# A change to a kernel

A Trainium2 kernel in raw Bass. Each change is traced through the code before it is run; then its result is given, and at the end why.

## The inputs

From the reference program:

~~~python
kernel_name = 'mk_rec_standalone_d1_rec_r8_ec5f32'
_drawn_inputs = setup_inputs
def setup_inputs(seed: int=0):
    np.random.seed(seed)
    _w = jnp.asarray
    def _rec_inputs():
        import jax
        import jax.numpy as jnp
        _rk = jax.random.key(seed)
        r_x0 = jax.random.bernoulli(jax.random.fold_in(_rk, 1), 1e-05, (1024, 12500)).astype(jnp.float32)
        r_x1 = jax.random.bernoulli(jax.random.fold_in(_rk, 2), 2e-05, (1024, 6250)).astype(jnp.float32)
        r_x2 = jax.random.bernoulli(jax.random.fold_in(_rk, 3), 5e-05, (1024, 2500)).astype(jnp.float32)
        r_x3 = jax.random.bernoulli(jax.random.fold_in(_rk, 4), 0.0001, (1024, 1250)).astype(jnp.float32)
        r_x4 = jax.random.bernoulli(jax.random.fold_in(_rk, 5), 0.0002, (1024, 625)).astype(jnp.float32)
        r_x5 = jax.random.bernoulli(jax.random.fold_in(_rk, 6), 0.0005, (1024, 250)).astype(jnp.float32)
        r_x6 = jax.random.bernoulli(jax.random.fold_in(_rk, 7), 0.001, (1024, 1000)).astype(jnp.float32)
        r_x7 = jax.random.bernoulli(jax.random.fold_in(_rk, 8), 0.002, (1024, 500)).astype(jnp.float32)
        r_x8 = jax.random.bernoulli(jax.random.fold_in(_rk, 9), 0.005, (1024, 200)).astype(jnp.float32)
        r_x9 = jax.random.bernoulli(jax.random.fold_in(_rk, 10), 0.01, (1024, 100)).astype(jnp.float32)
        return (r_x0, r_x1, r_x2, r_x3, r_x4, r_x5, r_x6, r_x7, r_x8, r_x9)
    r_x0, r_x1, r_x2, r_x3, r_x4, r_x5, r_x6, r_x7, r_x8, r_x9 = _rec_inputs()
    def _L0_rec_setup():
        import jax, jax.numpy as jnp
        import numpy as np
        VOCABS = [12500, 6250, 2500, 1250, 625, 250, 1000, 500, 200, 100]
        BATCH = 1024
        EMB_DIM = 64
        key = jax.random.key(seed)
        inp = {}
        for i, v in enumerate(VOCABS):
            key, k_idx, k_w = jax.random.split(key, 3)
            idx = jax.random.randint(k_idx, (BATCH,), 0, v)
            inp[f'x{i}'] = jax.nn.one_hot(idx, v, dtype=jnp.float32)
            inp[f'w{i}'] = jax.random.normal(k_w, (v, EMB_DIM), dtype=jnp.float32) * 0.05
        return inp
    _L0_rec_all = _L0_rec_setup()
    _L0_rec_in = {k: v for k, v in _L0_rec_all.items() if k in ('w0', 'w1', 'w2', 'w3', 'w4', 'w5', 'w6', 'w7', 'w8', 'w9')}
    del _L0_rec_all
    return {'r_x0': r_x0, 'r_x1': r_x1, 'r_x2': r_x2, 'r_x3': r_x3, 'r_x4': r_x4, 'r_x5': r_x5, 'r_x6': r_x6, 'r_x7': r_x7, 'r_x8': r_x8, 'r_x9': r_x9, 'L0_rec_w0': _L0_rec_in['w0'], 'L0_rec_w1': _L0_rec_in['w1'], 'L0_rec_w2': _L0_rec_in['w2'], 'L0_rec_w3': _L0_rec_in['w3'], 'L0_rec_w4': _L0_rec_in['w4'], 'L0_rec_w5': _L0_rec_in['w5'], 'L0_rec_w6': _L0_rec_in['w6'], 'L0_rec_w7': _L0_rec_in['w7'], 'L0_rec_w8': _L0_rec_in['w8'], 'L0_rec_w9': _L0_rec_in['w9']}
def setup_inputs(seed=0):
    import zlib
    import numpy as np
    out = dict(_drawn_inputs(seed))
    spreads = {}
    factors = {}
    for name, (base, spread) in spreads.items():
        noise = np.random.default_rng([zlib.crc32(name.encode()), seed]).standard_normal(out[name].shape)
        drawn = base * np.exp(spread * noise) if base else spread * noise
        out[name] = jnp.asarray(drawn.astype(out[name].dtype))
    for name, factor in factors.items():
        out[name] = (out[name] * factor).astype(out[name].dtype)
    return out
~~~

## The kernel

This version passes the check below. Lines that stand in the diff are not repeated here, as marked.

~~~python
from contextlib import ExitStack
import concourse.bass as bass
from concourse import mybir
# ... lines 4 to 10 stand in the diff
P = 128
# ... lines 12 to 44 stand in the diff
        self.slot, self.turn = k % SLOTS, k // SLOTS
        self.tail = tile + n == TILES[table]
# ... lines 47 to 55 stand in the diff
            at += n
        for chunk in self.chunks:
            chunk.group = self
# ... lines 59 to 77 stand in the diff
    x_tail = [x[P * (n - 1):P * (n - 1) + rows] for n, rows, x in zip(TILES, TAIL, xs)]
    w_dram = [w.rearrange("(p t) d -> p (t d)", p=P) for w in ws]
    with ExitStack() as ctx:
        def sb(name, shape, dt):
            return ctx.enter_context(nc.sbuf_tensor(name, shape, dt))
        def sem(name):
# ... lines 84 to 124 stand in the diff
        flag_ready = sem("flag_ready")
        stored = sem("stored")
        gx_landed = sem("gx_landed")
        gw_landed = sem("gw_landed")
        gx_ready = sem("gx_ready")
        g_multiplied = sem("g_multiplied")
        g_added = sem("g_added")
# ... lines 132 to 166 stand in the diff
                at = chunk.tile * BATCH
                sp.dma_start(x_of(chunk),
# ... lines 169 to 186 stand in the diff
            odd = sp.value_load(odd_flag[0:1, 0:1], min_val=0, max_val=FLAG_MAX)
            sp.wait_ge(stored, 16 * (NT + 1))
            with sp.If(odd != 0):
                for t in range(NT):
                    base = sum(TILES[:t])
                    def load_tile(i, rows, x):
                        sp.wait_ge(g_multiplied, base + i + 1)
                        sp.dma_start(in_slot(0, BATCH)[0:rows], x).then_inc(gx_landed, 16)
                        sp.dma_start(g_weights[:, 0, :], w_dram[t][:, bass.ds(i * D, D)]
                                     ).then_inc(gw_landed, 16)
                    if TILES[t] > 1:
                        with sp.Fori(0, TILES[t] - 1) as i:
# ... lines 199 to 214 stand in the diff
                    act.wait_ge(x_multiplied, chunk.k - SETS + 1)
                nc.scalar.activation(
# ... lines 217 to 318 stand in the diff
                for t in range(NT):
                    base = sum(TILES[:t])
                    def multiply_tile(i, rows):
                        pe.wait_ge(gx_landed, 16 * (base + i + 1))
                        pe.wait_ge(gw_landed, 16 * (base + i + 1))
                        pe.wait_ge(gx_ready, 2 * (base + i + 1))
                        for b in range(NB):
                            block_b = slice(b * P, (b + 1) * P)
                            nc.tensor.matmul(sums[:, b, 0:D], in_slot(0, BATCH)[0:rows, block_b],
                                             g_weights[0:rows, 0, :], start=True, stop=True,
                                             skip_group_check=True)
                            last = nc.tensor.matmul(sums[:, b, D:2 * D],
                                                    in_slot(1, BATCH)[0:rows, block_b],
                                                    g_weights[0:rows, 1, :], start=False, stop=True,
                                                    skip_group_check=True)
                        last.then_inc(g_multiplied, 1)
                    if TILES[t] > 1:
                        with pe.Fori(0, TILES[t] - 1) as i:
                            multiply_tile(i, P)
                    multiply_tile(TILES[t] - 1, TAIL[t])
# ... lines 339 to 347 stand in the diff
                    dve.wait_ge(ones_counted, chunk.k - 1)
                nc.vector.tensor_scalar(
# ... lines 350 to 400 stand in the diff
            odd = dve.value_load(odd_flag[0:1, 0:1], min_val=0, max_val=FLAG_MAX)
            with dve.If(odd != 0):
                steps = [0]
                def g_link(ins):
# ... lines 405 to 419 stand in the diff
                        dve.wait_ge(gw_landed, 16 * (base + i + 1))
                        x, w = in_slot(0, BATCH)[0:rows], g_weights[:, 0, :]
                        nc.vector.tensor_tensor(in_slot(1, BATCH)[0:rows], x, x, ALU.mult
                                                ).then_inc(gx_ready, 1)
# ... lines 424 to 438 stand in the diff
    import concourse.bacc as _bacc
    from concourse.bass_utils import run_bass_kernel_spmd as _run
    nc = _bacc.Bacc("TRN2", target_bir_lowering=False, num_devices=1)
    arrays, xs, ws = {}, [], []
    for i, (tiles, rows) in enumerate(zip(TILES, TAIL)):
        x, w = _np.asarray(inputs[f"r_x{i}"]), _np.asarray(inputs[f"L0_rec_w{i}"])
        full = P * (tiles - 1)
        x = _np.pad(x.T, ((0, full + rows - VOCABS[i]), (0, 0)))
        w = _np.pad(w, ((0, full + P - VOCABS[i]), (0, 0)))
        w = _np.concatenate([w[:full].reshape(P, tiles - 1, D), w[full:].reshape(P, 1, D)], 1)
        for name, a, aps in ((f"in_x{i}_dram", x, xs), (f"in_w{i}_dram", w.reshape(P * tiles, D), ws)):
            a = _np.ascontiguousarray(a)
            arrays[name] = a
            aps.append(nc.dram_tensor(name, a.shape, F32, kind="ExternalInput").ap())
    out = nc.dram_tensor("out_0_dram", (NT + 1, P, NB, D), F32, kind="ExternalOutput").ap()
    rec_kernel(nc, xs, ws, out)
    r = _run(nc, [arrays], core_ids=[0])
    got = r.results[0]["out_0_dram"]
    return _np.ascontiguousarray(got.transpose(2, 1, 0, 3).reshape(BATCH, (NT + 1) * D))
~~~

## The check

Each version is built for the chip and then run in the instruction-level simulator with its race detector on. The run must end, and the outputs must be finite and agree with the reference within bounds. A version can fail by a data race, a semaphore race, a deadlock, NaN or inf, wrong values, a read of memory that it has not written, or a refusal by the build. The simulator fills memory that was never written with NaN and refuses most reads of bytes that still belong to an earlier tile.

## Change 1, to the kernel above

~~~diff
--- before.py
+++ after.py
@@ -4,7 +4,7 @@
 ALU = mybir.AluOpType
 ACT = mybir.ActivationFunctionType
 F32 = mybir.dt.float32
-BF16 = mybir.dt.bfloat16
+F32R = mybir.dt.float32r
 U32 = mybir.dt.uint32
 U8 = mybir.dt.uint8
 I32 = mybir.dt.int32
@@ -12,33 +12,34 @@
 D = 64
 BATCH = 1024
 NB = BATCH // P
-PARTS = 6
-PD = PARTS * D
+HALF = BATCH // 2
 VOCABS = [12500, 6250, 2500, 1250, 625, 250, 1000, 500, 200, 100]
 NT = len(VOCABS)
 TILES = [-(-v // P) for v in VOCABS]
 TAIL = [-(-(v - P * (tiles - 1)) // 16) * 16 for v, tiles in zip(VOCABS, TILES)]
 FULL = [2, 2, 2, 2]
-ROUNDS = [
-    [(8, [[1, 1]]), (6, [[2, 2, 2, 1, 1]]), (4, [[2, 2, 1]]), (9, [[1]]), (5, [[1, 1]])],
-    [(3, [[2, 2, 2], [2, 1, 1]])],
-    [(2, [FULL, [2, 2, 2], [2, 2, 1, 1]])],
-    [(1, [FULL] * 6 + [[1]])],
-    [(0, [FULL] * 12 + [[1, 1]])],
-    [(7, [[2, 1, 1]])],
+ORDER = [
+    (8, [[1, 1]]),
+    (9, [[1]]),
+    (5, [[1, 1]]),
+    (4, [[2, 2, 1]]),
+    (7, [[2, 1, 1]]),
+    (3, [[2, 2, 2], [2, 1, 1]]),
+    (2, [FULL, [2, 2, 2], [2, 2, 1, 1]]),
+    (1, [FULL] * 6 + [[1]]),
+    (0, [FULL] * 12 + [[1, 1]]),
+    (6, [[2, 2, 2, 1, 1]]),
 ]
-LAST_ROUND = len(ROUNDS) - 1
-ORDER = [t for one in ROUNDS for t, _ in one]
-LAST = ORDER[-1]
-FIRSTS = len(ROUNDS[0])
-Q_PLACE = FIRSTS + 1
-PLACE = {t: n + 1 + (n >= FIRSTS) for n, t in enumerate(ORDER)}
+LAST = ORDER[-1][0]
 CHUNK = max(FULL)
 GROUP = sum(FULL)
 SLOTS = 8
-BUFFERS = 4
-LEAD = 2
-SETS = 6
+SETS = 5
+WHOLES = 3
+PAIRS = 4
+AHEAD = 3
+COPY_AFTER, TURN_AFTER, ADD_AFTER = 2, 3, 5
+PROBE = 1.0 + 2.0 ** -20
 class Chunk:
     def __init__(self, k, table, tile, n, at):
         self.k, self.table, self.tile, self.n, self.at = k, table, tile, n, at
@@ -47,9 +48,9 @@
         self.rows = TAIL[table] if self.tail else P
         self.group = None
 class Group:
-    def __init__(self, g, round_, table, tile, sizes, k):
-        self.g, self.round, self.table, self.tile = g, round_, table, tile
-        self.tiles, self.buffer, self.turn = sum(sizes), g % BUFFERS, g // BUFFERS
+    def __init__(self, g, place, table, tile, sizes, k):
+        self.g, self.place, self.table, self.tile = g, place, table, tile
+        self.tiles, self.whole, self.turn, self.pair = sum(sizes), g % WHOLES, g // WHOLES, g % PAIRS
         self.chunks, at = [], 0
         for n in sizes:
             self.chunks.append(Chunk(k + len(self.chunks), table, tile + at, n, at))
@@ -59,19 +60,21 @@
         self.end = k + len(sizes)
 def plan():
     groups, k = [], 0
-    for n, one in enumerate(ROUNDS):
-        for table, lists in one:
-            tile = 0
-            for sizes in lists:
-                groups.append(Group(len(groups), n, table, tile, sizes, k))
-                k, tile = groups[-1].end, tile + sum(sizes)
-            assert tile == TILES[table] and lists[-1][-1] == 1
+    for n, (table, lists) in enumerate(ORDER):
+        tile = 0
+        for sizes in lists:
+            groups.append(Group(len(groups), n, table, tile, sizes, k))
+            k, tile = groups[-1].end, tile + sum(sizes)
+        assert tile == TILES[table] and lists[-1][-1] == 1
     return groups
 GROUPS = plan()
 CHUNKS = [chunk for group in GROUPS for chunk in group.chunks]
 NGROUPS, NCHUNKS = len(GROUPS), len(CHUNKS)
-BEGINS = [min(c.k for g in GROUPS if g.round == n for c in g.chunks) for n in range(len(ROUNDS))] + [NCHUNKS]
+BEGIN = [min(g.chunks[0].k for g in GROUPS if g.place == n) for n in range(NT)]
+END = [max(g.end for g in GROUPS if g.place == n) for n in range(NT)]
 FLAG_MAX = P * NCHUNKS * CHUNK * BATCH
+def due(k, after):
+    return [n for n in range(NT - 1) if min(END[n] - 1 + after, NCHUNKS - 1) == k]
 def rec_kernel(nc, xs, ws, out):
     x_dram = [x[0:P * (n - 1)].rearrange("(p t) b -> p (t b)", p=P) if n > 1 else None
               for n, x in zip(TILES, xs)]
@@ -84,41 +87,41 @@
             return ctx.enter_context(nc.semaphore(name))
         sums = ctx.enter_context(nc.psum_tensor("sums", [P, NB, 512], F32))
         x_ring = sb("x_ring", [P, SLOTS * CHUNK * BATCH], F32)
-        pieces = [sb(f"pieces{i}", [P, 3, 2, GROUP, D], F32) for i in range(BUFFERS)]
+        is_set = [sb(f"is_set{i}", [P, CHUNK * BATCH], F32R) for i in range(SETS)]
         is_one = [sb(f"is_one{i}", [P, CHUNK * BATCH], U8) for i in range(2)]
-        is_set = [sb(f"is_set{i}", [P, CHUNK * BATCH], BF16) for i in range(SETS)]
         one_counts = sb("one_counts", [P, NCHUNKS], F32)
         set_counts = sb("set_counts", [P, NCHUNKS], F32)
-        odd_counts = sb("odd_counts", [P, NCHUNKS], F32)
+        odd_counts = sb("odd_counts", [P, NCHUNKS + 1], F32)
         odd_total = sb("odd_total", [P, 1], F32)
         odd_flag = sb("odd_flag", [1, 1], I32)
-        ones = sb("ones", [P, 1], F32)
-        stages = [sb(f"stage{i}", [P, NB, PD], F32) for i in range(2)]
-        low_sum = sb("low_sum", [P, NB, D], F32)
-        q_low = sb("q_low", [P, NB, D], F32)
-        q_round = sb("q_round", [P, NB, D], F32)
-        emb_sum = sb("emb_sum", [P, NB, D], F32)
-        results = sb("results", [P, NT + 2, NB, D], F32)
-        q_total = results[:, Q_PLACE, :, :]
+        ones = sb("ones", [P, P], F32)
+        identity = sb("identity", [P, P], F32)
+        probe = sb("probe", [P, 1], F32)
+        probe_high = sb("probe_high", [P, 1], F32R)
+        whole = [sb(f"whole{i}", [P, 2, GROUP, D], F32) for i in range(WHOLES)]
+        high = [sb(f"high{i}", [P, GROUP, 2 * D], F32R) for i in range(PAIRS)]
+        low = [sb(f"low{i}", [P, GROUP, 2 * D], F32R) for i in range(PAIRS)]
+        turned = [sb(f"turned{i}", [P, BATCH], F32) for i in range(2)]
+        total = sb("total", [P, NB, 2, D], F32)
+        results = sb("results", [P, NT + 1, NB, D], F32)
         g_weights = sb("g_weights", [P, 2, D], F32)
-        w_landed = [sem(f"w_landed{i}") for i in range(BUFFERS)]
+        w_landed = [sem(f"w_landed{i}") for i in range(WHOLES)]
         x_landed = [sem(f"x_landed{s}") for s in range(SLOTS)]
         x_multiplied = sem("x_multiplied")
         ones_counted = sem("ones_counted")
         set_counted = sem("set_counted")
         squared = sem("squared")
-        rest_ready = sem("rest_ready")
-        pieces_ready = sem("pieces_ready")
+        high_ready = sem("high_ready")
+        probe_ready = sem("probe_ready")
+        parts_ready = sem("parts_ready")
         constants = sem("constants")
-        bank_summed = sem("bank_summed")
-        bank_copied = sem("bank_copied")
-        combined = sem("combined")
-        q_combined = sem("q_combined")
+        unit_ready = sem("unit_ready")
+        sums_copied = sem("sums_copied")
+        sums_turned = sem("sums_turned")
+        emb_copied = sem("emb_copied")
         added = sem("added")
-        q_added = sem("q_added")
-        half_read = sem("half_read")
+        squared_sum = sem("squared_sum")
         fm_ready = sem("fm_ready")
-        last_emb = sem("last_emb")
         odd_compared = sem("odd_compared")
         odd_ready = sem("odd_ready")
         odd_summed = sem("odd_summed")
@@ -132,35 +135,22 @@
         g_chain = sem("g_chain")
         g_done = sem("g_done")
         block = ctx.enter_context(nc.Block())
-        lower, upper = slice(0, NB // 2), slice(NB // 2, NB)
         def in_slot(slot, elements):
             at = slot * CHUNK * BATCH
             return x_ring[:, at:at + elements]
         def x_of(chunk):
             return in_slot(chunk.slot, chunk.n * BATCH)[0:chunk.rows]
-        def piece(group, kind):
-            return pieces[group.buffer][:, kind, :, 0:group.tiles, :]
-        def piece_upper(group, kind):
-            return pieces[group.buffer][:, kind].bitcast(BF16).rearrange(
-                "p m t (d h) -> p m t d h", h=2)[:, :, 0:group.tiles, :, 1]
-        def tile_parts(chunk, t):
-            return pieces[chunk.group.buffer][0:chunk.rows, :, :, chunk.at + t].bitcast(BF16).rearrange(
-                "p k m (d h) -> p k m d h", h=2)[:, :, :, :, 1]
-        def wait_bank(eng, n, b):
-            if b < NB - 1:
-                eng.wait_ge(bank_summed, (NB - 1) * n + b + 1)
-            else:
-                eng.wait_ge(x_multiplied, BEGINS[n + 1])
+        def part_of(group, part):
+            return part[group.pair][:, 0:group.tiles, :].rearrange("p t (m d) -> p m t d", m=2)
+        def summing(n, half):
+            return 2 * (n % 2) + half
+        def turning(n):
+            at = 4 + 2 * (n % 2)
+            return sums[:, at:at + 2, :].rearrange("p a (b m d) -> p (a b) m d", m=2, d=D)
+        halves = (slice(0, NB // 2), slice(NB // 2, NB))
         @block.sync
         def _(sp):
-            def load_w(group):
-                if group.g >= BUFFERS:
-                    sp.wait_ge(x_multiplied, GROUPS[group.g - BUFFERS].end)
-                at = group.tile * D
-                sp.dma_start(pieces[group.buffer][:, 0, 0, 0:group.tiles, :],
-                             w_dram[group.table][:, at:at + group.tiles * D]
-                             ).then_inc(w_landed[group.buffer], 16)
-            def load_x(chunk):
+            for chunk in CHUNKS:
                 if chunk.k >= SLOTS:
                     sp.wait_ge(ones_counted, chunk.k - SLOTS + 1)
                     sp.wait_ge(set_counted, chunk.k - SLOTS + 1)
@@ -169,18 +159,9 @@
                              x_tail[chunk.table] if chunk.tail else
                              x_dram[chunk.table][:, at:at + chunk.n * BATCH]
                              ).then_inc(x_landed[chunk.slot], 16)
-            load_w(GROUPS[0])
-            for group in GROUPS:
-                for chunk in group.chunks:
-                    load_x(chunk)
-                    if chunk.at == 0:
-                        for ahead in range(1 if not group.g else LEAD, LEAD + 1):
-                            if group.g + ahead < NGROUPS:
-                                load_w(GROUPS[group.g + ahead])
-            for n, one in enumerate(ROUNDS[:-1]):
-                sp.wait_ge(added, n + 1)
-                for t, _ in one:
-                    sp.dma_start(out[t + 1], results[:, PLACE[t], :, :]).then_inc(stored, 16)
+            for n, (t, _) in enumerate(ORDER[:-1]):
+                sp.wait_ge(emb_copied, n + 1)
+                sp.dma_start(out[t + 1], results[:, t + 1, :, :]).then_inc(stored, 16)
             sp.wait_ge(fm_ready, 1)
             sp.dma_start(out[0], results[:, 0, :, :]).then_inc(stored, 16)
             sp.wait_ge(flag_ready, 1)
@@ -199,16 +180,22 @@
                             load_tile(i, P, x_dram[t][:, bass.ds(i * BATCH, BATCH)])
                     load_tile(TILES[t] - 1, TAIL[t], x_tail[t])
                 sp.wait_ge(g_done, 1)
-                sp.dma_start(out[0], results[:, 0, :, :]).then_inc(stored, 16)
-                for t in range(NT):
-                    sp.dma_start(out[t + 1], results[:, PLACE[t], :, :]).then_inc(stored, 16)
+                for n in range(NT + 1):
+                    sp.dma_start(out[n], results[:, n, :, :]).then_inc(stored, 16)
                 sp.wait_ge(stored, 2 * 16 * (NT + 1))
         @block.scalar
         def _(act):
+            def load_w(group):
+                if group.g >= WHOLES:
+                    act.wait_ge(parts_ready, group.g - WHOLES + 1)
+                at = group.tile * D
+                act.dma_start(whole[group.whole][:, 0, 0:group.tiles, :],
+                              w_dram[group.table][:, at:at + group.tiles * D]
+                              ).then_inc(w_landed[group.whole], 16)
             def square(group):
-                act.wait_ge(w_landed[group.buffer], 16 * (group.turn + 1))
-                whole = pieces[group.buffer][:, 0, :, 0:group.tiles, :]
-                nc.scalar.activation(whole[:, 1], whole[:, 0], ACT.Square).then_inc(squared, 1)
+                act.wait_ge(w_landed[group.whole], 16 * (group.turn + 1))
+                w = whole[group.whole][:, :, 0:group.tiles, :]
+                nc.scalar.activation(w[:, 1], w[:, 0], ACT.Square).then_inc(squared, 1)
             def count_set(chunk):
                 act.wait_ge(x_landed[chunk.slot], 16 * (chunk.turn + 1))
                 if chunk.k >= SETS:
@@ -217,102 +204,109 @@
                     is_set[chunk.k % SETS][0:chunk.rows, 0:chunk.n * BATCH],
                     x_of(chunk).bitcast(U32), ACT.Sign,
                     accum_out=set_counts[0:chunk.rows, chunk.k:chunk.k + 1]).then_inc(set_counted, 1)
-            def copy_out(n):
-                if n >= 3:
-                    act.wait_ge(added, n - 1)
-                    act.wait_ge(q_added, n - 2)
-                for b in range(NB):
-                    wait_bank(act, n, b)
-                    if n == 0:
-                        bank = sums[:, b, 0:(FIRSTS + 1) * D].rearrange("p (r d) -> p r d", d=D)
-                        nc.scalar.activation(results[:, 1:Q_PLACE + 1, b, :], bank, ACT.Copy
-                                             ).then_inc(bank_copied, 1)
-                    else:
-                        nc.scalar.activation(stages[n % 2][:, b, :], sums[:, b, 0:PD], ACT.Copy
-                                             ).then_inc(bank_copied, 1)
-            act.wait_ge(constants, 3)
-            for group in GROUPS[:LEAD]:
+            def copy_sums(n):
+                act.wait_ge(x_multiplied, END[n])
+                if n >= 2:
+                    act.wait_ge(sums_turned, n - 1)
+                at = summing(n, 0)
+                nc.scalar.activation(turned[n % 2][:, :].rearrange("p (a b) -> p a b", a=2),
+                                     sums[:, at:at + 2, :], ACT.Copy).then_inc(sums_copied, 1)
+            def copy_emb(n, t):
+                act.wait_ge(sums_turned, n + 1)
+                nc.scalar.activation(results[:, t + 1, :, :], turning(n)[:, :, 0, :], ACT.Copy
+                                     ).then_inc(emb_copied, 1)
+            for group in GROUPS[:AHEAD]:
+                load_w(group)
+            act.wait_ge(constants, 4)
+            for group in GROUPS[:AHEAD - 1]:
                 square(group)
             for group in GROUPS:
                 for c, chunk in enumerate(group.chunks):
                     count_set(chunk)
-                    if c == min(2, len(group.chunks) - 1) and group.g + LEAD < NGROUPS:
-                        square(GROUPS[group.g + LEAD])
-                    if chunk.k in BEGINS[1:-1]:
-                        copy_out(BEGINS.index(chunk.k) - 1)
-            for step, banks in enumerate((lower, upper)):
-                act.wait_ge(half_read, step + 1)
-                nc.scalar.activation(results[:, PLACE[LAST], banks, :], sums[:, banks, 0:D], ACT.Copy
-                                     ).then_inc(last_emb, 1)
-            act.wait_ge(last_emb, 2)
-            act.dma_start(out[LAST + 1], results[:, PLACE[LAST], :, :]).then_inc(stored, 16)
+                    if c == min(1, len(group.chunks) - 1):
+                        if group.g + AHEAD < NGROUPS:
+                            load_w(GROUPS[group.g + AHEAD])
+                    if c == min(2, len(group.chunks) - 1) and group.g + AHEAD - 1 < NGROUPS:
+                        square(GROUPS[group.g + AHEAD - 1])
+                    for n in due(chunk.k, COPY_AFTER):
+                        copy_sums(n)
+                    for n in due(chunk.k, ADD_AFTER):
+                        copy_emb(n, ORDER[n][0])
+            n = NT - 1
+            act.wait_ge(x_multiplied, END[n])
+            act.wait_ge(sums_turned, n - 1)
+            for half in range(2):
+                nc.scalar.activation(turned[n % 2][:, half * HALF:(half + 1) * HALF],
+                                     sums[:, summing(n, half), :], ACT.Copy).then_inc(sums_copied, 1)
+            for half, blocks in enumerate(halves):
+                act.wait_ge(added, n + half + 1)
+                nc.scalar.activation(results[:, LAST + 1, blocks, :], turning(n)[:, blocks, 0, :],
+                                     ACT.Copy).then_inc(emb_copied, 1)
+            act.wait_ge(emb_copied, NT + 1)
+            act.dma_start(out[LAST + 1], results[:, LAST + 1, :, :]).then_inc(stored, 16)
             act.wait_ge(odd_summed, 1)
-            nc.scalar.activation(odd_flag[0:1, 0:1], sums[0:1, NB - 1, 0:1], ACT.Copy
+            nc.scalar.activation(odd_flag[0:1, 0:1], sums[0:1, summing(NT - 2, 0), 0:1], ACT.Copy
                                  ).then_inc(flag_ready, 1)
         @block.gpsimd
         def _(pool):
-            def split(group):
-                pool.wait_ge(squared, group.g + 1)
-                nc.gpsimd.tensor_tensor(piece(group, 1), piece(group, 0), piece_upper(group, 0),
-                                        ALU.subtract).then_inc(rest_ready, 1)
-                pool.wait_ge(rest_ready, group.g + 1)
-                nc.gpsimd.tensor_tensor(piece(group, 2), piece(group, 1), piece_upper(group, 1),
-                                        ALU.subtract).then_inc(pieces_ready, 1)
-            def add_squares(n):
-                stage = stages[n % 2]
-                pool.wait_ge(bank_copied, NB * (n + 1))
-                nc.gpsimd.tensor_tensor(q_low[:, :, :], stage[:, :, 3 * D:4 * D],
-                                        stage[:, :, 5 * D:], ALU.add).then_inc(q_combined, 1)
-                pool.wait_ge(q_combined, 2 * n - 1)
-                nc.gpsimd.tensor_tensor(q_round[:, :, :], q_low[:, :, :], stage[:, :, D:2 * D],
-                                        ALU.add).then_inc(q_combined, 1)
-                pool.wait_ge(q_combined, 2 * n)
-                nc.gpsimd.tensor_tensor(q_total, q_total, q_round[:, :, :], ALU.add
-                                        ).then_inc(q_added, 1)
-                pool.wait_ge(q_added, n)
-            begun = {g.round: g.g for g in reversed(GROUPS)}
+            pool.wait_ge(constants, 4)
+            nc.gpsimd.affine_select(identity[:, :], ones[:, :], [[-1, P]], ALU.is_equal, 0.0, base=0,
+                                    channel_multiplier=1).then_inc(unit_ready, 1)
+            nc.gpsimd.tensor_copy(probe_high[:, :], probe[:, :]).then_inc(probe_ready, 1)
             for group in GROUPS:
-                split(group)
-                for n in range(1, LAST_ROUND):
-                    if group.g == min(begun[n + 1] + LEAD, NGROUPS - 1):
-                        add_squares(n)
+                g = group.g
+                w, upper = whole[group.whole][:, :, 0:group.tiles, :], part_of(group, high)
+                pool.wait_ge(squared, g + 1)
+                if g >= PAIRS:
+                    pool.wait_ge(x_multiplied, GROUPS[g - PAIRS].end)
+                nc.gpsimd.tensor_copy(upper, w).then_inc(high_ready, 1)
+                pool.wait_ge(high_ready, g + 1)
+                nc.gpsimd.tensor_tensor(part_of(group, low), w, upper.bitcast(F32),
+                                        ALU.subtract).then_inc(parts_ready, 1)
         @block.tensor
         def _(pe):
-            places = {t: (i, len(one)) for n, one in enumerate(ROUNDS) for i, (t, _) in enumerate(one)
-                      if n in (0, LAST_ROUND)}
-            def products(chunk, b, t, first):
-                at = t * BATCH + b * P
-                x = is_set[chunk.k % SETS][0:chunk.rows, at:at + P]
-                parts = tile_parts(chunk, t)
-                if chunk.table not in places:
-                    return nc.tensor.matmul(sums[:, b, 0:PD], x, parts, start=first, stop=False,
-                                            skip_group_check=True)
-                at, q_at = places[chunk.table]
-                columns = sums[:, b, :].rearrange("p (r d) -> p r d", d=D)
-                for kind in (2, 1, 0):
-                    last = nc.tensor.matmul(columns[:, at:q_at + 1:q_at - at, :], x, parts[:, kind],
-                                            start=first and kind == 2, stop=False,
-                                            skip_group_check=True)
-                return last
-            pe.wait_ge(constants, 3)
+            def multiply(chunk):
+                group, n = chunk.group, chunk.group.place
+                pe.wait_ge(set_counted, chunk.k + 1)
+                if chunk.k == BEGIN[n] and n >= 2:
+                    pe.wait_ge(sums_copied, n - 1)
+                x = is_set[chunk.k % SETS]
+                for t in range(chunk.n):
+                    for part in (low, high):
+                        w = part[group.pair][0:chunk.rows, chunk.at + t, :]
+                        first = chunk.k == BEGIN[n] and t == 0 and part is low
+                        for half in range(2):
+                            at = t * BATCH + half * HALF
+                            last = nc.tensor.matmul(sums[:, summing(n, half), :], w,
+                                                    x[0:chunk.rows, at:at + HALF], start=first,
+                                                    stop=False, skip_group_check=True)
+                last.then_inc(x_multiplied, 1)
+            def turn(n, blocks):
+                for b in range(blocks.start, blocks.stop):
+                    last = nc.tensor.transpose(turning(n)[:, b, :, :],
+                                               turned[n % 2][:, b * P:(b + 1) * P], identity[:, :])
+                last.then_inc(sums_turned, 1)
+            pe.wait_ge(constants, 4)
+            pe.wait_ge(unit_ready, 1)
             for group in GROUPS:
-                pe.wait_ge(pieces_ready, group.g + 1)
-                n = group.round
+                pe.wait_ge(parts_ready, group.g + 1)
                 for chunk in group.chunks:
-                    pe.wait_ge(set_counted, chunk.k + 1)
-                    first = chunk.k == BEGINS[n]
-                    for b in range(NB):
-                        if first and n:
-                            pe.wait_ge(bank_copied, NB * (n - 1) + b + 1)
-                        for t in range(chunk.n):
-                            last = products(chunk, b, t, first and t == 0)
-                        if chunk.k == BEGINS[n + 1] - 1 and b < NB - 1:
-                            last.then_inc(bank_summed, 1)
-                    last.then_inc(x_multiplied, 1)
-            pe.wait_ge(last_emb, 2)
+                    multiply(chunk)
+                    for n in due(chunk.k, TURN_AFTER):
+                        pe.wait_ge(sums_copied, n + 1)
+                        if n >= 2:
+                            pe.wait_ge(emb_copied, n - 1)
+                            pe.wait_ge(added, n - 1)
+                        turn(n, slice(0, NB))
+            n = NT - 1
+            pe.wait_ge(emb_copied, n - 1)
+            pe.wait_ge(added, n - 1)
+            for half, blocks in enumerate(halves):
+                pe.wait_ge(sums_copied, n + half + 1)
+                turn(n, blocks)
             pe.wait_ge(odd_ready, 1)
-            nc.tensor.matmul(sums[0:1, NB - 1, 0:1], odd_total[:, :], ones[:, :], start=True,
-                             stop=True, skip_group_check=True).then_inc(odd_summed, 1)
+            nc.tensor.matmul(sums[0:1, summing(NT - 2, 0), 0:1], odd_total[:, :], ones[:, 0:1],
+                             start=True, stop=True, skip_group_check=True).then_inc(odd_summed, 1)
             pe.wait_ge(flag_ready, 1)
             odd = pe.value_load(odd_flag[0:1, 0:1], min_val=0, max_val=FLAG_MAX)
             with pe.If(odd != 0):
@@ -339,9 +333,10 @@
         @block.vector
         def _(dve):
             nc.vector.memset(ones[:, :], 1.0).then_inc(constants, 1)
+            nc.vector.memset(probe[:, :], PROBE).then_inc(constants, 1)
             nc.vector.memset(one_counts[:, :], 0.0).then_inc(constants, 1)
             nc.vector.memset(set_counts[:, :], 0.0).then_inc(constants, 1)
-            dve.wait_ge(constants, 3)
+            dve.wait_ge(constants, 4)
             def count_ones(chunk):
                 dve.wait_ge(x_landed[chunk.slot], 16 * (chunk.turn + 1))
                 if chunk.k >= 2:
@@ -350,51 +345,39 @@
                     is_one[chunk.k % 2][0:chunk.rows, 0:chunk.n * BATCH], x_of(chunk), 1.0, None,
                     ALU.is_equal, ALU.add,
                     accum_out=one_counts[0:chunk.rows, chunk.k:chunk.k + 1]).then_inc(ones_counted, 1)
-            def combine(n):
-                dve.wait_ge(bank_copied, NB * (n + 1))
-                if n == 0:
-                    nc.vector.tensor_reduce(
-                        emb_sum[:, :, :],
-                        results[:, 1:FIRSTS + 1, :, :].rearrange("p t b d -> p b d t"),
-                        mybir.AxisListType.X, ALU.add).then_inc(added, 1)
+            def add(n):
+                dve.wait_ge(emb_copied, n + 1)
+                if not n:
+                    nc.vector.tensor_copy(total[:, :, :, :], turning(n)).then_inc(added, 1)
                     return
-                emb, stage = results[:, PLACE[ROUNDS[n][0][0]], :, :], stages[n % 2]
-                nc.vector.tensor_tensor(low_sum[:, :, :], stage[:, :, 2 * D:3 * D],
-                                        stage[:, :, 4 * D:5 * D], ALU.add).then_inc(combined, 1)
-                dve.wait_ge(combined, 2 * n - 1)
-                nc.vector.tensor_tensor(emb, low_sum[:, :, :], stage[:, :, 0:D], ALU.add
-                                        ).then_inc(combined, 1)
-                dve.wait_ge(combined, 2 * n)
-                nc.vector.tensor_tensor(emb_sum[:, :, :], emb_sum[:, :, :], emb, ALU.add
+                dve.wait_ge(added, n)
+                nc.vector.tensor_tensor(total[:, :, :, :], turning(n), total[:, :, :, :], ALU.add
                                         ).then_inc(added, 1)
-            combine_at = {min(BEGINS[n + 1] + SLOTS, NCHUNKS - 1): [] for n in range(LAST_ROUND)}
-            for n in range(LAST_ROUND):
-                combine_at[min(BEGINS[n + 1] + SLOTS, NCHUNKS - 1)].append(n)
             for chunk in CHUNKS:
                 count_ones(chunk)
-                for n in combine_at.get(chunk.k, []):
-                    combine(n)
+                for n in due(chunk.k, ADD_AFTER):
+                    add(n)
             dve.wait_ge(ones_counted, NCHUNKS)
             dve.wait_ge(set_counted, NCHUNKS)
-            nc.vector.tensor_tensor(odd_counts[:, :], set_counts[:, :], one_counts[:, :], ALU.subtract
-                                    ).then_inc(odd_compared, 1)
-            dve.wait_ge(odd_compared, 1)
+            nc.vector.tensor_tensor(odd_counts[:, 0:NCHUNKS], set_counts[:, :], one_counts[:, :],
+                                    ALU.subtract).then_inc(odd_compared, 1)
+            dve.wait_ge(probe_ready, 1)
+            nc.vector.tensor_scalar(odd_counts[:, NCHUNKS:], probe_high[:, :].bitcast(F32), 1.0, None,
+                                    ALU.not_equal).then_inc(odd_compared, 1)
+            dve.wait_ge(odd_compared, 2)
             nc.vector.tensor_reduce(odd_total[:, :], odd_counts[:, :], mybir.AxisListType.X,
                                     ALU.add).then_inc(odd_ready, 1)
-            dve.wait_ge(added, LAST_ROUND)
-            dve.wait_ge(q_added, LAST_ROUND - 1)
-            for banks in (lower, upper):
-                wait_bank(dve, LAST_ROUND, banks.stop - 1)
-                nc.vector.tensor_tensor(emb_sum[:, banks, :], sums[:, banks, 0:D],
-                                        emb_sum[:, banks, :], ALU.add)
-                nc.vector.tensor_tensor(q_total[:, banks, :], sums[:, banks, D:2 * D],
-                                        q_total[:, banks, :], ALU.add).then_inc(half_read, 1)
-            dve.wait_ge(half_read, 2)
-            fm = results[:, 0, :, :]
-            nc.vector.scalar_tensor_tensor(out=fm, in0=emb_sum[:, :, :], scalar=0.5,
-                                           in1=emb_sum[:, :, :], op0=ALU.mult, op1=ALU.mult
-                                           ).then_inc(combined, 1)
-            dve.wait_ge(combined, 2 * (LAST_ROUND - 1) + 1)
+            n = NT - 1
+            emb_sum, q_total, fm = total[:, :, 0, :], total[:, :, 1, :], results[:, 0, :, :]
+            dve.wait_ge(added, n)
+            for half, blocks in enumerate(halves):
+                dve.wait_ge(sums_turned, n + half + 1)
+                nc.vector.tensor_tensor(total[:, blocks, :, :], turning(n)[:, blocks, :, :],
+                                        total[:, blocks, :, :], ALU.add).then_inc(added, 1)
+            dve.wait_ge(added, NT + 1)
+            nc.vector.scalar_tensor_tensor(out=fm, in0=emb_sum, scalar=0.5, in1=emb_sum, op0=ALU.mult,
+                                           op1=ALU.mult).then_inc(squared_sum, 1)
+            dve.wait_ge(squared_sum, 1)
             nc.vector.scalar_tensor_tensor(out=fm, in0=q_total, scalar=-0.5, in1=fm,
                                            op0=ALU.mult, op1=ALU.add).then_inc(fm_ready, 1)
             dve.wait_ge(flag_ready, 1)
@@ -405,15 +388,13 @@
                     ins.then_inc(g_chain, 1)
                     steps[0] += 1
                     dve.wait_ge(g_chain, steps[0])
-                q = q_total
                 dve.wait_ge(stored, 16 * (NT + 1))
                 dve.wait_ge(x_multiplied, NCHUNKS)
                 nc.vector.nop().then_inc(g_multiplied, 1)
-                g_link(nc.vector.memset(q, 0.0))
-                g_link(nc.vector.memset(emb_sum[:, :, :], 0.0))
+                g_link(nc.vector.memset(total[:, :, :, :], 0.0))
                 for t in range(NT):
                     base = sum(TILES[:t])
-                    emb = results[:, PLACE[t], :, :]
+                    emb = results[:, t + 1, :, :]
                     g_link(nc.vector.memset(emb, 0.0))
                     def add_tile(i, rows):
                         dve.wait_ge(gx_landed, 16 * (base + i + 1))
@@ -424,15 +405,16 @@
                         nc.vector.tensor_tensor(g_weights[:, 1, :], w, w, ALU.mult).then_inc(gx_ready, 1)
                         dve.wait_ge(g_multiplied, base + i + 2)
                         nc.vector.tensor_tensor(emb, emb, sums[:, :, 0:D], ALU.add)
-                        nc.vector.tensor_tensor(q, q, sums[:, :, D:2 * D], ALU.add).then_inc(g_added, 1)
+                        nc.vector.tensor_tensor(q_total, q_total, sums[:, :, D:2 * D], ALU.add
+                                                ).then_inc(g_added, 1)
                         dve.wait_ge(g_added, base + i + 1)
                     if TILES[t] > 1:
                         with dve.Fori(0, TILES[t] - 1) as i:
                             add_tile(i, P)
                     add_tile(TILES[t] - 1, TAIL[t])
-                    g_link(nc.vector.tensor_tensor(emb_sum[:, :, :], emb_sum[:, :, :], emb, ALU.add))
-                g_link(nc.vector.tensor_tensor(fm, emb_sum[:, :, :], emb_sum[:, :, :], ALU.mult))
-                g_link(nc.vector.tensor_tensor(fm, fm, q, ALU.subtract))
+                    g_link(nc.vector.tensor_tensor(emb_sum, emb_sum, emb, ALU.add))
+                g_link(nc.vector.tensor_tensor(fm, emb_sum, emb_sum, ALU.mult))
+                g_link(nc.vector.tensor_tensor(fm, fm, q_total, ALU.subtract))
                 nc.vector.tensor_scalar(fm, fm, 0.5, None, ALU.mult).then_inc(g_done, 1)
 def kernel(**inputs):
     import numpy as _np
~~~

### Trace

1. Hunks in order.
 - Constants: BF16 becomes F32R; ROUNDS becomes ORDER, one table at a time; SETS 5, WHOLES 3, PAIRS 4, AHEAD 3, plus `due`.
 - Buffers: `is_set` in F32R, `whole`, `high`, `low`, `turned`, `identity`, `probe`, `total`; `results` has NT+1 places.
 - Helpers: `summing` uses banks 0-3, `turning` banks 4-7.
 - sync: its chunk loop loads x only, table stores after `emb_copied`.
 - scalar: loads w, squares, `copy_sums`, `copy_emb`, final halves.
 - gpsimd: identity, probe copy, high/low split.
 - tensor: weights stationary, x moving (512 columns), then transposes.
 - vector: `add`, probe test, final halves, fallback on `total`.
 - Among the removed waits: `bank_summed`, `bank_copied`, `q_added`, `half_read`, `last_emb`.

2. Plan. TILES = 98, 49, 20, 10, 5, 2, 8, 4, 2, 1. Lists: table 2 gives 8+6+6=20, table 1 gives 48+1, table 0 gives 96+2, table 6 gives 8. The assert holds. END = 2, 3, 5, 8, 11, 17, 28, 53, 103, 108; BEGIN = 0, 2, 3, 5, 8, 11, 17, 28, 53, 103. NCHUNKS=108, NGROUPS=31. Copies fall after chunks 3, 4, 6, 9, 12, 18, 29, 54, 104; turns after 4, 5, 7, 10, 13, 19, 30, 55, 105; adds after 6, 7, 9, 12, 15, 21, 32, 57, 107.

3. Space, per partition: x_ring 65536, is_set 40960, is_one 4096, whole 12288, high and low 32768, turned 8192, total 4096, results 22528, the rest about 2.8 KB. The sum is near 193300 bytes, under about 208 KiB. PSUM is one tensor of eight banks.

4. Weight buffers. Does `load_w(g)` overwrite `whole` too early? It waits `parts_ready >= g-2`, the low subtraction of group g-3, which is the last reader; the pool had waited `squared`, so the scalar read of that buffer is finished too. Each `w_landed` has one transfer in flight, and `16*(turn+1)` fits. `high` and `low` of pair g%4 wait `x_multiplied >= GROUPS[g-4].end`. Low waits `high_ready g+1`, so `parts_ready` covers both.

5. `is_set` and `x_ring`. `count_set` k waits `x_multiplied k-4`, the last user of that fifth slot. x loads wait both counters at k-7. Tails write `0:rows` and the matmul reads `0:chunk.rows`, within `n*BATCH`. No unwritten bytes are read.

6. Layout. `part_of` maps p t (m d) to p m t d, matching `w` as [P,2,tiles,D]. Stationary is [rows,128], moving [rows,512], output [128,512] in one bank: row m*64+d, column batch. `turned` keeps that; transposing columns b*128 gives [batch,(m d)], written to `turning(n)[:, b]`. Two banks of 4 blocks give 8 blocks. Emb is m=0 and squares m=1, as the consumers index them.

7. Accumulation flags. `first` holds at BEGIN[n], t=0, part low, for each half: one start in each of the two banks. The Trainium skill (PSUM page) says a first matmul clears bits across the bank in the written quadrants; M=128 covers all four and no other group shares the bank. The transposes here share banks but do not accumulate.

8. Bank reuse. Table n at BEGIN[n] waits `sums_copied n-1`, so copy n-2 is done: n=2 at chunk 3 needs copy 0; n=9 at chunk 103 needs 8, copies 0..7. `copy_sums(n)` waits `x_multiplied END[n]` and, for n>=2, `sums_turned n-1`, which frees `turned[n%2]`. Turn n waits `emb_copied n-1` and `added n-1`, so both readers of those banks are past. `add(n)` waits `emb_copied n+1`, so ScalarE and VectorE do not read a bank together. Closed.

9. Could these waits circle? At chunk 3 scalar issues copy 0, needing PE through chunk 1. PE at chunk 3 needs copy 0, but set 3 is counted first. After chunk 4 PE needs copy 0 for turn 0; after chunk 5 it needs copy 1, issued at chunk 4. Scalar after 6 needs `sums_turned 1`, available at PE chunk 4. After 7 it needs 2, PE chunk 5. PE after 7 needs `emb_copied 1` and `added 1`, issued at chunk 6. Middle, n=5: copy after 18, turn after 19, emb after 21, each engine following in that order. n=8: 104, 105, 107.

10. Weight side of the same question. At group g scalar waits `parts_ready g+1`; squares for g were issued earlier, and the pool waits only on groups four back. Groups 0 and 1 have 2 and 1 chunks: `load_w(3)` needs group 0 split, squared before the loop. Group 30 was loaded at group 27. DVE stalled at add n holds x loads only nine chunks later, while scalar needs x through that same chunk. No cycle.

11. The end. Scalar waits `x_multiplied 108` and `sums_turned 8`, copying banks 2 and 3: `sums_copied` 10, 11. PE waits `emb_copied 8`, `added 8`, then 10 and 11; turns write banks 6 and 7. DVE waits `sums_turned` 10 and 11 and raises `added` to 10 and 11; scalar waits those before reading banks 6 and 7. Half 0 read by scalar beside half 1 on DVE is two different banks. `emb_copied` reaches 9+2=11=NT+1. Stores: 9+1+1=11, matching `16*(NT+1)`.

12. Final arithmetic. `added NT+1` orders both halves before fm; `squared_sum` orders the second op. It gives 0.5*e*e - 0.5*q. Odd counts: 108 columns plus the probe, both behind `odd_compared 2`; `set_counts` and `one_counts` were zeroed. The odd matmul uses bank 0, whose last reader, copy 8, is covered by `sums_copied 11`.

13. Does the split lose precision? If an F32R write rounds, high plus the rounded remainder keeps nearly all of fp32, and x is 0 or 1. If it does not round, `probe_high` stays 1+2^-20, `not_equal` gives 1 and the flag selects the fp32 fallback, which clears `total` and `results` after `stored`. Both ways stay accurate.

14. Legality. GpSimd touches only SBUF. DVE takes one PSUM input. The fp32 transpose writes fp32 PSUM. F32R operands are produced as F32R by scalar and pool. `affine_select` gives p-j==0, an identity, waited through `unit_ready`. The transpose output is a [128,2,64] view of 128 contiguous columns; the Trainium skill does not say how the builder checks that shape, and the same holds for F32R. Some risk stays there.

15. Weighing. No race, cycle or unwritten read appears. The riskiest new access is turn n overwriting banks 4-7, closed by `pe.wait_ge(emb_copied, n - 1)` and `pe.wait_ge(added, n - 1)`. The expected result is a pass, with a build refusal over F32R or the transpose view as the leftover chance.

Verdict before the run: it passes the check (chance of passing: 83 in 100).

### Result

The version passed the check. It also gave the right result on a Trainium2 chip.

## Why change 1 passed

A near version failed with a data race:

~~~text
PsumBankConflict: PSUM bank conflict (core 0): Activation READ(sums) and the earlier DVE READ(sums) both use PSUM bank 4, partitions 0-31, and nothing orders them: the earlier instruction is DVE instruction #12 and engine Activation is only synchronized with DVE instructions through #4.
Prior Instruction I-2813 : DVE TensorCopy wait:S[sums_turned]>=1 out=[dt.float32@total_set:[[1024, 128], [1, 1024]]] in=[dt.float32@sums_set+2048:[[4096, 128], [1, 1024]]]  update:S[added]++1
[cut]
~~~

From that version to this one:

~~~diff
--- before.py
+++ after.py
@@ -240,5 +240,5 @@
                                      sums[:, summing(n, half), :], ACT.Copy).then_inc(sums_copied, 1)
             for half, blocks in enumerate(halves):
-                act.wait_ge(sums_turned, n + half + 1)
+                act.wait_ge(added, n + half + 1)
                 nc.scalar.activation(results[:, LAST + 1, blocks, :], turning(n)[:, blocks, 0, :],
                                      ACT.Copy).then_inc(emb_copied, 1)
@@ -347,5 +347,5 @@
                     accum_out=one_counts[0:chunk.rows, chunk.k:chunk.k + 1]).then_inc(ones_counted, 1)
             def add(n):
-                dve.wait_ge(sums_turned, n + 1)
+                dve.wait_ge(emb_copied, n + 1)
                 if not n:
                     nc.vector.tensor_copy(total[:, :, :, :], turning(n)).then_inc(added, 1)
~~~

The weak point is the pair of readers behind each turn: ScalarE's `copy_emb(n)` and VectorE's `add(n)` both read `turning(n)`. For n = 0 that is banks 4 and 5. The printed version keeps them apart with `dve.wait_ge(emb_copied, n + 1)`, which `copy_emb` raises on completion. In the last table the order is reversed: ScalarE waits `act.wait_ge(added, n + half + 1)`, which VectorE's two half additions raise to 10 and 11.

In the near version both engines waited only on `sums_turned`. The message names the DVE TensorCopy with `wait:S[sums_turned]>=1`, reading from element 2048 of `sums`, which is bank 4, against an Activation read of the same bank. That is `add(0)` beside `copy_emb(0)`, so the second hunk removes it. The first hunk orders the same kind of pair in banks 6 and 7; the printed message does not show that pair, so its failure is not run.

The deciding rule stands in the Trainium skill's PSUM page, and the message agrees: two engines may not use one bank and quadrant at once, two reads included. Reuse by the next turn is closed separately, by `pe.wait_ge(emb_copied, n - 1)` and `pe.wait_ge(added, n - 1)`. The chip run also gave the right result.

The trace in hindsight. The forecast was right. Step 8 decided it: it closed the two readers of banks 4 to 7 with `emb_copied n+1`, the wait that the near version lacked. Step 11 closed the last table with `added` 10 and 11 and found the two halves in banks 6 and 7. Recounted: 31 groups, 108 chunks, copies after 3 to 104, turns after 4 to 105, adds after 6 to 107, `emb_copied` 11 and 11 stores. Steps 13 and 14 rested partly on a guess about F32R and the [128,2,64] transpose view. The result settles that the build accepts both and that the values are right; it does not show whether the fallback ran.

To carry over. When a change makes ScalarE and VectorE both read one PSUM result, check that one reader waits on the other's completion semaphore, since sharing the producer's semaphore leaves two reads free to meet in a bank. Check the separately written last iteration for the same order.
